# A change to a kernel

A Trainium2 kernel in Tile for eight cores. Each change is traced through the code before it is run; then its result is given, and at the end why.

## The inputs

The reference program's inputs, by name, type and shape, before any split over the cores:

~~~text
L0_attn_x: bfloat16 [16, 256, 256]
L0_attn_W_q: bfloat16 [256, 256]
L0_attn_W_kv: bfloat16 [256, 256]
L0_attn_W_o: bfloat16 [256, 256]
L0_ffn_select_weight: bfloat16 [8, 256, 8]
L0_ffn_select_mean_diff: bfloat16 [8, 256]
L0_ffn_imp_center: bfloat16 [8]
L0_ffn_imp_slope: bfloat16 [8]
L0_ffn_lora_update: bfloat16 [8, 256, 8]
L0_ffn_lora_degen: bfloat16 [8, 256, 8]
L0_ffn_bias_w: bfloat16 [8, 256]
L0_ffn_debias_w: bfloat16 [8, 256]
L1_attn_W_qkv: bfloat16 [768, 256]
L1_attn_W_o: bfloat16 [256, 256]
L1_ffn_W_fc: bfloat16 [1024, 256]
L1_ffn_W_proj: bfloat16 [256, 1024]
~~~

## The kernel

This version passes the check below. Lines that stand in the diff are not repeated here, as marked.

~~~python
import numpy as np
import ml_dtypes
import concourse.bass as bass
import concourse.tile as tile
from concourse import mybir
from concourse.kernels.custom_comms.mesh import tile_mesh_allgather_device
FP = mybir.dt.float32
BF = mybir.dt.bfloat16
ACT = mybir.ActivationFunctionType
ALU = mybir.AluOpType
AX = mybir.AxisListType
ALL = [list(range(8))]
def input_shard_spec():
    every = ("core_a", "core_b", "hbm")
    return {
        "L0_attn_x": (every, None, None),
        "L1_ffn_W_fc": (every, None),
        "L1_ffn_W_proj": (None, every),
    }
def _constants():
    m = np.arange(16)
    re = np.zeros((8, 16))
    im = np.zeros((8, 16))
    re[0] = 0.25
    im[0] = 0.25 * (-1.0) ** m
    for k in range(1, 8):
        re[k] = np.sqrt(2.0) / 4 * np.cos(2 * np.pi * k * m / 16)
        im[k] = np.sqrt(2.0) / 4 * np.sin(2 * np.pi * k * m / 16)
    dft = np.zeros((128, 2, 8, 8))
    for h in range(8):
        dft[h * 16:h * 16 + 16, 0, h, :] = re.T
        dft[h * 16:h * 16 + 16, 1, h, :] = im.T
    inv = np.zeros((3, 8, 16))
    inv[0, 0] = 1.0
    inv[1, 0] = (-1.0) ** m
    for k in range(1, 8):
        inv[0, k] = np.cos(2 * np.pi * k * m / 16)
        inv[1, k] = -np.cos(2 * np.pi * k * m / 16)
        inv[2, k] = np.sin(2 * np.pi * k * m / 16)
    inv /= 16.0
    back = np.zeros((128, 3, 8, 8))
    for h in range(8):
        for x in range(3):
            back[h * 16:h * 16 + 16, x, h, :] = inv[x].T
    ones_h = np.zeros((128, 128))
    for h in range(16):
        ones_h[h * 8:h * 8 + 8, h * 8:h * 8 + 8] = 1.0
    tri = np.concatenate([np.triu(np.ones((128, 128))), np.ones((128, 128))], axis=1)
    sel = np.zeros((128, 8, 32))
    for c in range(8):
        for d in range(16):
            sel[c * 16 + d, c, d] = 1.0
    first = np.concatenate([np.eye(128), dft.reshape(128, 128)], axis=1)
    rest = np.concatenate([ones_h, tri, back.reshape(128, 192), sel.reshape(128, 256)], axis=1)
    diag = np.zeros((8, 136))
    for n in range(8):
        diag[n, n * 8:n * 8 + 8] = -1.0
        diag[n, 64 + n] = -0.5
        diag[n, 72 + n * 8:72 + n * 8 + 8] = -1.0
    bf = lambda a: np.ascontiguousarray(a).astype(ml_dtypes.bfloat16)
    return bf(first), bf(rest), diag.astype(np.float32)
def kernel(tc: tile.TileContext, ins: dict, outs: list) -> None:
    nc = tc.nc
    out = outs[0]
    np_first, np_rest, np_diag = _constants()
    first_d = nc.inline_tensor(np_first)
    rest_d = nc.inline_tensor(np_rest)
    diag_d = nc.inline_tensor(np_diag)
    nc.scalar.preload_act_table_set("natural_log_exp_and_others")
    import contextlib
    with contextlib.ExitStack() as es:
# ... lines 72 to 83 stand in the diff
        xv = ins["L0_attn_x"].rearrange("b (t p) d -> p (b t) d", p=128)
        nc.sync.dma_start(out=xt[:, 0:2, :], in_=xv[:, 0:2, :])
        wq = cst.tile([128, 2, 256], BF, name="wq")
        nc.scalar.dma_start(out=wq[:], in_=ins["L0_attn_W_q"].rearrange("(r p) d -> p r d", p=128))
        wkv = cst.tile([128, 2, 256], BF, name="wkv")
        nc.scalar.dma_start(out=wkv[:], in_=ins["L0_attn_W_kv"].rearrange("(r p) d -> p r d", p=128))
        nc.sync.dma_start(out=xt[:, 2:4, :], in_=xv[:, 2:4, :])
        rest = cst.tile([128, 128 + 256 + 192 + 256], BF, name="rest")
        nc.sync.dma_start(out=rest[:], in_=rest_d[:, :])
        wo = cst.tile([128, 2, 256], BF, name="wo")
        nc.scalar.dma_start(out=wo[:], in_=ins["L0_attn_W_o"].rearrange("(r p) d -> p r d", p=128))
        wsl = cst.tile([128, 8, 64], BF, name="wsl")
        nc.sync.dma_start(out=wsl[:, 0:4, :], in_=ins["L1_ffn_W_fc"].rearrange("p (g c) -> p g c", c=64))
        for dc in range(2):
            nc.sync.dma_start(
                out=wsl[:, 4 + 2 * dc:6 + 2 * dc, :],
                in_=ins["L1_ffn_W_proj"][dc * 128:dc * 128 + 128, :].rearrange("p (g c) -> p g c", c=64),
            )
        wraw = cst.tile([128, 3, 8, 16], BF, name="wraw")
        for i, nm in enumerate(["L0_ffn_select_weight", "L0_ffn_lora_update", "L0_ffn_lora_degen"]):
            nc.gpsimd.dma_start(out=wraw[:, i, :, :], in_=ins[nm].rearrange("n (p j) s -> p n (j s)", j=2))
        md = cst.tile([16, 256], BF, name="md")
        nc.gpsimd.dma_start(out=md[0:8, :], in_=ins["L0_ffn_select_mean_diff"][:, :])
        nc.gpsimd.dma_start(out=md[8:16, :], in_=ins["L0_ffn_debias_w"][:, :])
        zw = cst.tile([72, 256], BF, name="zw")
        nc.gpsimd.dma_start(out=zw[64:72, :], in_=ins["L0_ffn_bias_w"][:, :])
        cen = cst.tile([128, 2, 8], BF, name="cen")
        nc.gpsimd.dma_start(out=cen[:, 0, :], in_=ins["L0_ffn_imp_center"][:].unsqueeze(0).to_broadcast([128, 8]))
        nc.gpsimd.dma_start(out=cen[:, 1, :], in_=ins["L0_ffn_imp_slope"][:].unsqueeze(0).to_broadcast([128, 8]))
        diag = cst.tile([8, 136], FP, name="diag")
        nc.gpsimd.dma_start(out=diag[:], in_=diag_d[:, :])
        wqkv = cst.tile([128, 6, 256], BF, name="wqkv")
        nc.sync.dma_start(out=wqkv[:], in_=ins["L1_attn_W_qkv"].rearrange("(r p) d -> p r d", p=128))
        wo1 = cst.tile([128, 2, 256], BF, name="wo1")
        nc.sync.dma_start(out=wo1[:], in_=ins["L1_attn_W_o"].rearrange("(r p) d -> p r d", p=128))
        ident = first[:, 0:128]
        dft = first[:, 128:256]
        ones_h = rest[:, 0:128]
        tri = rest[:, 128:384]
        back = rest[:, 384:576].rearrange("p (x c) -> p x c", x=3)
        sel = rest[:, 576:832].rearrange("p (c m) -> p c m", c=8)
        eps5 = cst.tile([128, 1], FP, name="eps5")
        nc.vector.memset(eps5[:], 1e-5)
        eps7 = cst.tile([128, 1], FP, name="eps7")
# ... lines 128 to 135 stand in the diff
        vt = []
        for b in range(2):
            v = cst.tile([128, 4, 2, 4, 32], BF, name=f"vt{b}")
# ... lines 139 to 160 stand in the diff
                        p[:, (kc * 2 + t) * 128:(kc * 2 + t) * 128 + 128],
                        xt[:, 2 * b + t, kc * 128:kc * 128 + 128], ident,
                    )
            x_b = cst.tile([128, 2, 256], BF, name=f"xT{b}")
# ... lines 165 to 247 stand in the diff
        def ln_stats(z, name):
            st = wk.tile([128, 2, 6], FP, name="st" + name)
            mv = wk.tile([128, 2, 2], FP, name="mv" + name)
            rs = wk.tile([128, 2], FP, name="rs" + name)
            for t in range(2):
                nc.vector.bn_stats(out=st[:, t, :], in_=z[t])
                nc.vector.bn_aggr(out=mv[:, t, :], in_=st[:, t, :])
            rsqrt(rs[:], mv[:, :, 1], eps5[:])
            return mv, rs
        def ln_apply(dst, z, mv, rs):
            for t in range(2):
                nc.vector.tensor_scalar(
# ... lines 260 to 275 stand in the diff
                        kv[:, t * 256:t * 256 + 256], lhsT=xT[b][:, kc, t * 128:t * 128 + 128],
# ... lines 277 to 286 stand in the diff
                    start=(part == 0), stop=(part == 1),
                )
            rk = wk.tile([128, 2, 16], FP, name="rk")
            nc.vector.tensor_reduce(
                out=rk[:], in_=ksq[:].rearrange("p (t a h k) -> p t h a k", t=2, a=2, h=16), axis=AX.XY, op=ALU.add
            )
            rsqrt(rk[:], rk[:], None)
            rq = wk.tile([128, 256], FP, name="rq")
            rsqrt(rq[:], qn2[:, 0:256], None)
            kn = wk.tile([128, 2, 2, 128], BF, name="kn")
            for t in range(2):
                nc.vector.tensor_tensor(
                    out=kn[:, t, :, :].rearrange("p a (h k) -> p a h k", h=16),
                    in0=kv[:, t * 256:t * 256 + 256].rearrange("p (a h k) -> p a h k", a=2, h=16),
                    in1=rk[:, t, :].unsqueeze(1).unsqueeze(3).to_broadcast([128, 2, 16, 8]), op=ALU.mult,
# ... lines 302 to 311 stand in the diff
                nc.tensor.matmul(o[:, 128:256], lhsT=kn[:, 1, part, :], rhs=tri[:, 0:128], start=False, stop=True)
            cs = wk.tile([128, 2, 256], BF, name="cs")
            nc.scalar.copy(out=cs[:], in_=cum[:].rearrange("p (a c) -> p a c", a=2))
            pr = wk.tile([128, 4, 256], BF, name="pr")
# ... lines 316 to 322 stand in the diff
                    nc.tensor.matmul(
                        o, lhsT=pr[:, i, t * 128:t * 128 + 128], rhs=wox[:, x, :], start=(i == 0), stop=False
                    )
                for kc in range(2):
                    nc.tensor.matmul(
                        o[:, kc * 128:kc * 128 + 128], lhsT=xT[b][:, kc, t * 128:t * 128 + 128], rhs=ident,
                        start=False, stop=(kc == 1),
                    )
            zt = [z[:, t * 256:t * 256 + 256] for t in range(2)]
# ... lines 332 to 343 stand in the diff
                        p[:, (j * 2 + t) * 128:(j * 2 + t) * 128 + 128],
                        x_b[:, t, bass.ds(j, 128, step=2)], ident,
# ... lines 346 to 352 stand in the diff
                    nc.tensor.matmul(o, lhsT=x1T[:, j * 2 + t, :], rhs=wf[:, j, :], start=(j == 0), stop=False)
                nc.tensor.matmul(o, lhsT=one8[:], rhs=mc[:], start=False, stop=True)
            fv = f[:, 0:272].rearrange("p (t c) -> p t c", t=2)
            fsq = wk.tile([128, 2, 64], FP, name="fsq")
            nc.scalar.activation(out=fsq[:], in_=fv[:, :, 0:64], func=ACT.Square)
            r2 = wk.tile([128, 2], FP, name="r2")
            nc.vector.tensor_tensor(out=r2[:], in0=rs[:], in1=rs[:], op=ALU.mult)
            nx2 = wk.tile([128, 2], FP, name="nx2")
            nc.vector.scalar_tensor_tensor(
                out=nx2[:], in0=mv[:, :, 1], scalar=256.0, in1=r2[:], op0=ALU.mult, op1=ALU.mult
            )
            ga = wk.tile([128, 2, 8], FP, name="ga")
            nc.vector.scalar_tensor_tensor(
# ... lines 366 to 414 stand in the diff
                nc.vector.scalar_tensor_tensor(
                    out=y[:, t, :], in0=x_b[:, t, :], scalar=om[:, t:t + 1], in1=z[:, t * 256:t * 256 + 256],
                    op0=ALU.mult, op1=ALU.add,
                )
            yt = [y[:, t, :] for t in range(2)]
# ... lines 420 to 426 stand in the diff
                        p[:, (kc * 2 + t) * 128:(kc * 2 + t) * 128 + 128], x2[:, t, kc * 128:kc * 128 + 128], ident
# ... lines 428 to 439 stand in the diff
                        l0 = -((g - 256 * i) // 3)
                        l1 = -((g - 256 * (i + 1)) // 3)
                        n = l1 - l0
                        u0 = 3 * l0 + g - 256 * i
                        for kc in range(2):
                            nc.tensor.matmul(
                                mv_[:, m, bass.ds(u0, n, step=3)],
                                lhsT=wqkvT[:, kc, g * 256 + m * 128:g * 256 + m * 128 + 128],
                                rhs=x2T[b][:, kc, l0:l1], start=(kc == 0), stop=(kc == 1),
# ... lines 449 to 455 stand in the diff
                            sp[32 * j:32 * j + 32, c, :], lhsT=sel[:, c % 8, :],
                            rhs=ms[:, c // 8, 64 * j:64 * j + 64], start=True, stop=True,
                            tile_position=(0, 32 * j),
# ... lines 459 to 468 stand in the diff
                    nc.tensor.transpose(p[:, o:o + 128], vs[:, hh * 256 + kc * 128:hh * 256 + kc * 128 + 128], ident)
            v = vt[b]
            nc.vector.tensor_copy(
# ... lines 472 to 478 stand in the diff
                    s = pb.tile([128, 2, 2, 256], FP, tag="s", name="s")
                    for jj in range(2):
                        j = jp * 2 + jj
                        for kc in range(2):
                            nc.tensor.matmul(
                                s[:, jj, kc, :],
                                lhsT=ks[32 * j:32 * j + 16, hh * 256 + kc * 128:hh * 256 + kc * 128 + 128],
                                rhs=qs[32 * j:32 * j + 16, hh * 256:hh * 256 + 256], start=True, stop=True,
                                tile_position=(32 * j, 0),
                            )
                    pe = wk4.tile([128, 2, 2, 256], BF, name="pe")
                    nc.scalar.activation(out=pe[:], in_=s[:], func=ACT.Exp, scale=0.25)
                    for jj in range(2):
                        j = jp * 2 + jj
                        h = j * 4 + hh
                        for qc in range(2):
                            for kc in range(2):
                                nc.tensor.matmul(
                                    ov[qc][:, h, :], lhsT=pe[:, jj, kc, qc * 128:qc * 128 + 128],
                                    rhs=v[:, hh, kc, j, 0:17], start=(kc == 0), stop=(kc == 1),
                                )
            at = wk.tile([128, 2, 256], BF, name="at")
            for qc in range(2):
                rc = wk.tile([128, 16], FP, name="rc")
                nc.vector.reciprocal(out=rc[:], in_=ov[qc][:, :, 16])
                nc.vector.tensor_tensor(
# ... lines 505 to 511 stand in the diff
                        p[:, (kc * 2 + t) * 128:(kc * 2 + t) * 128 + 128], at[:, t, kc * 128:kc * 128 + 128], ident
# ... lines 513 to 519 stand in the diff
                    nc.tensor.matmul(
                        o, lhsT=aT[:, kc, t * 128:t * 128 + 128], rhs=wo1T[:, kc, :], start=(kc == 0), stop=False
                    )
                for kc in range(2):
                    nc.tensor.matmul(
                        o[:, kc * 128:kc * 128 + 128], lhsT=x2T[b][:, kc, t * 128:t * 128 + 128], rhs=ident,
                        start=False, stop=(kc == 1),
                    )
            zt = [z[:, t * 256:t * 256 + 256] for t in range(2)]
# ... lines 529 to 538 stand in the diff
                        p[:, (kc * 2 + t) * 128:(kc * 2 + t) * 128 + 128], x_b[:, t, kc * 128:kc * 128 + 128], ident
                    )
            x3T = wk.tile([128, 2, 256], BF, name="x3T")
# ... lines 542 to 550 stand in the diff
                            hp[:, rr * 256:rr * 256 + 256], lhsT=wall[:, rp * 2 + rr, kc * 128:kc * 128 + 128],
                            rhs=x3T[:, kc, :], start=(kc == 0), stop=(kc == 1),
                        )
                s_ = slice(rp * 2, rp * 2 + 2)
                nc.scalar.activation(
# ... lines 556 to 577 stand in the diff
                nc.vector.scalar_tensor_tensor(
                    out=y[:, t, :], in0=z[:, t * 256:t * 256 + 256], scalar=rm[:, t:t + 1], in1=x_b[:, t, :],
                    op0=ALU.mult, op1=ALU.add,
                )
            yt = [y[:, t, :] for t in range(2)]
            mv, rs = ln_stats(yt, "4")
            ob = wk.tile([128, 2, 256], BF, name="ob")
            ln_apply([ob[:, t, :] for t in range(2)], yt, mv, rs)
            oall = cst.tile([128, 8, 512], BF, name=f"oall{b}")
            tile_mesh_allgather_device(
                tc, oall[:], ob[:].rearrange("p t d -> p (t d)"), "R p f -> S p R f", replica_groups=ALL
            )
            ovw = out.rearrange("(r b) (t p) d -> b t p r d", b=2, p=128)
            for t in range(2):
# ... lines 592 to 594 stand in the diff
~~~

## The check

Each version is built for the chip and then run in the instruction-level simulator with its race detector on. The run must end, and the outputs must be finite and agree with the reference within bounds. A version can fail by a data race, a semaphore race, a deadlock, NaN or inf, wrong values, a read of memory that it has not written, or a refusal by the build. The simulator fills memory that was never written with NaN and refuses most reads of bytes that still belong to an earlier tile. Tile gives a tile its slot at its first write; tiles of one tag take their slots in the order in which the code first writes them, while other ready work may be reordered; a deadlock over slots is found when the kernel is built. The race detector takes semaphore waits and drains, with what follows from them, as order. Queue order serves between TensorE's matmuls and transposes, except in the row-tile case below; on another engine it does not order a compute instruction's write after an earlier compute instruction's read, whatever the distance. It also counts as data races, when nothing orders them, two engines on one PSUM bank and 32-partition quadrant, reads included; two matmuls from different row tiles of one tiling mode into one bank and quadrant; and two Pool instructions in which different Q7 cores both read or both write the same 16 partitions, the cores being counted from each operand's start partition. A wait on an engine's compute instruction covers its earlier compute instructions. Most reads of SBUF or PSUM bytes last written under another tensor's name are refused, padding included.

## Change 1, to the kernel above

~~~diff
--- before.py
+++ after.py
@@ -72,12 +72,16 @@
         cst = es.enter_context(tc.sbuf_pool(name="cst", bufs=1))
         wk = es.enter_context(tc.sbuf_pool(name="wk", bufs=2))
         wk4 = es.enter_context(tc.sbuf_pool(name="wk4", bufs=4))
-        ps = es.enter_context(tc.psum_pool(name="ps", bufs=4))
+        pg = [es.enter_context(tc.psum_pool(name=f"pg{i}", bufs=2)) for i in range(2)]
         pb = es.enter_context(tc.psum_pool(name="pb", bufs=2))
-        def bank(name):
-            return ps.tile([128, 512], FP, tag="b", name=name)
-        def bank16(name):
-            return ps.tile([128, 1024], BF, tag="b", name=name)
+        def bank(b, name):
+            return pg[b].tile([128, 512], FP, tag="b", name=name)
+        def bank16(b, name):
+            return pg[b].tile([128, 1024], BF, tag="b", name=name)
+        def wide(name):
+            return pb.tile([128, 1024], FP, tag="s", name=name)
+        def wide16(name):
+            return pb.tile([128, 2048], BF, tag="s", name=name)
         first = cst.tile([128, 256], BF, name="first")
         nc.scalar.dma_start(out=first[:], in_=first_d[:, :])
         xt = cst.tile([128, 4, 256], BF, name="xt")
@@ -128,8 +132,6 @@
         nc.vector.memset(eps7[:], float(np.finfo(np.float32).eps))
         one8 = cst.tile([8, 128], BF, name="one8")
         nc.vector.memset(one8[:], 1.0)
-        one1 = cst.tile([128, 1], BF, name="one1")
-        nc.vector.memset(one1[:], 1.0)
         tie = cst.tile([128, 8], FP, name="tie")
         for n in range(8):
             nc.vector.memset(tie[:, n:n + 1], float(8 - n))
@@ -139,22 +141,22 @@
             nc.gpsimd.memset(v[:], 1.0)
             vt.append(v)
         wqk = cst.tile([128, 2, 2, 256], BF, name="wqk")
+        p = wide("pw")
+        pv = p[:].rearrange("p (i kc part c) -> p i kc part c", i=2, kc=2, part=2)
         for i, w in enumerate([wq, wkv]):
-            p = bank("pw")
-            pv = p[:].rearrange("p (kc part c) -> p kc part c", kc=2, part=2)
             for kc in range(2):
                 for r in range(2):
                     nc.tensor.matmul(
-                        pv[:, kc, :, r * 64:r * 64 + 64], lhsT=w[:, r, kc * 128:kc * 128 + 128],
+                        pv[:, i, kc, :, r * 64:r * 64 + 64], lhsT=w[:, r, kc * 128:kc * 128 + 128],
                         rhs=dft.rearrange("p (a c) -> p a c", a=2), start=True, stop=True,
                     )
             if i == 0:
-                nc.vector.tensor_copy(out=wqk[:, i, :, :], in_=p[:].rearrange("p (a c) -> p a c", a=2))
+                nc.vector.tensor_copy(out=wqk[:, i, :, :], in_=p[:, 0:512].rearrange("p (a c) -> p a c", a=2))
             else:
-                nc.scalar.copy(out=wqk[:, i, :, :], in_=p[:].rearrange("p (a c) -> p a c", a=2))
+                nc.scalar.copy(out=wqk[:, i, :, :], in_=p[:, 512:1024].rearrange("p (a c) -> p a c", a=2))
         xT = []
         for b in range(2):
-            p = bank16("pxT")
+            p = bank16(b, "pxT")
             for kc in range(2):
                 for t in range(2):
                     nc.tensor.transpose(
@@ -165,83 +167,104 @@
             nc.vector.tensor_copy(out=x_b[:], in_=p[:, 0:512].rearrange("p (a c) -> p a c", a=2))
             xT.append(x_b)
         woT = cst.tile([128, 2, 256], BF, name="woT")
-        p = bank16("pwo")
-        for r in range(2):
-            for o in range(2):
-                nc.tensor.transpose(
-                    p[:, r * 256 + o * 128:r * 256 + o * 128 + 128], wo[:, o, r * 128:r * 128 + 128], ident
-                )
-        nc.scalar.copy(out=woT[:], in_=p[:, 0:512].rearrange("p (a c) -> p a c", a=2))
         wox = cst.tile([128, 3, 256], BF, name="wox")
-        for x in range(3):
-            p = bank("pwx")
+        def weights_wo():
+            p = wide16("pwo")
             for r in range(2):
+                for o in range(2):
+                    nc.tensor.transpose(
+                        p[:, r * 256 + o * 128:r * 256 + o * 128 + 128], wo[:, o, r * 128:r * 128 + 128], ident
+                    )
+            nc.vector.tensor_copy(out=woT[:], in_=p[:, 0:512].rearrange("p (a c) -> p a c", a=2))
+            p = wide("pwx")
+            for x in range(3):
+                for r in range(2):
+                    nc.tensor.matmul(
+                        p[r * 64:r * 64 + 64, x * 256:x * 256 + 256], lhsT=back[:, x, :], rhs=woT[:, r, :],
+                        start=True, stop=True,
+                    )
+            nc.scalar.copy(out=wox[:], in_=p[:, 0:768].rearrange("p (x c) -> p x c", x=3))
+        mdT = cst.tile([128, 2, 16], BF, name="mdT")
+        wf = cst.tile([128, 2, 136], BF, name="wf")
+        dg = cst.tile([128, 2, 64], BF, name="dg")
+        mc = cst.tile([8, 136], BF, name="mc")
+        slc = cst.tile([128, 2, 8], FP, name="slc")
+        def weights_ffn0():
+            wr = wraw[:].rearrange("p w n (j s) -> p w n j s", j=2)
+            p = wide16("pmd")
+            for j in range(2):
+                nc.tensor.transpose(p[:, j * 16:j * 16 + 16], md[:, bass.ds(j, 128, step=2)], ident[0:16, 0:16])
+            nc.vector.tensor_copy(out=mdT[:], in_=p[:, 0:32].rearrange("p (j n) -> p j n", j=2))
+            for j in range(2):
+                nc.gpsimd.tensor_copy(out=wf[:, j, 0:64].rearrange("p (n s) -> p n s", n=8), in_=wr[:, 0, :, j, :])
+                nc.gpsimd.tensor_copy(out=wf[:, j, 64:72], in_=mdT[:, j, 0:8])
+                nc.gpsimd.tensor_copy(out=wf[:, j, 72:136].rearrange("p (n s) -> p n s", n=8), in_=wr[:, 1, :, j, :])
+                nc.gpsimd.tensor_copy(out=dg[:, j, :].rearrange("p (n s) -> p n s", n=8), in_=wr[:, 2, :, j, :])
+            nc.gpsimd.tensor_copy(out=slc[:, 0, :], in_=cen[:, 1, :])
+            nc.gpsimd.tensor_tensor(out=slc[:, 1, :], in0=cen[:, 0, :], in1=cen[:, 1, :], op=ALU.mult)
+            p = wide("pmc")
+            for j in range(2):
+                nc.tensor.matmul(p[0:8, 0:72], lhsT=mdT[:, j, 0:8], rhs=wf[:, j, 0:72], start=(j == 0), stop=(j == 1))
+            for j in range(2):
                 nc.tensor.matmul(
-                    p[r * 64:r * 64 + 64, 0:256], lhsT=back[:, x, :], rhs=woT[:, r, :], start=True, stop=True
-                )
-            nc.scalar.copy(out=wox[:, x, :], in_=p[:, 0:256])
-        sab = wk.tile([128, 8], FP, name="sab")
-        nc.vector.tensor_reduce(out=sab[:], in_=wsl[:], axis=AX.X, op=ALU.add, apply_absolute_value=True)
-        scl = wk.tile([128, 8], BF, name="scl")
-        nc.vector.tensor_scalar(out=scl[:], in0=sab[:], scalar1=1.0 / 64, scalar2=1e-8, op0=ALU.mult, op1=ALU.max)
-        thr = wk.tile([128, 2, 8], FP, name="thr")
-        nc.vector.tensor_scalar(out=thr[:, 0, :], in0=scl[:], scalar1=257.0 / 512, scalar2=None, op0=ALU.mult)
-        nc.vector.tensor_scalar(out=thr[:, 1, :], in0=scl[:], scalar1=-257.0 / 512, scalar2=None, op0=ALU.mult)
-        gt = wk.tile([128, 8, 64], BF, name="gt")
-        lt = wk.tile([128, 8, 64], BF, name="lt")
-        b864 = [128, 8, 64]
-        nc.vector.tensor_tensor(out=gt[:], in0=wsl[:], in1=thr[:, 0, :].unsqueeze(2).to_broadcast(b864), op=ALU.is_gt)
-        nc.vector.tensor_tensor(out=lt[:], in0=wsl[:], in1=thr[:, 1, :].unsqueeze(2).to_broadcast(b864), op=ALU.is_lt)
-        nc.gpsimd.tensor_tensor(out=gt[:], in0=gt[:], in1=lt[:], op=ALU.subtract)
-        nc.gpsimd.tensor_tensor(out=gt[:], in0=gt[:], in1=scl[:].unsqueeze(2).to_broadcast(b864), op=ALU.mult)
-        p = bank16("ptw")
-        gf = gt[:].rearrange("p g c -> p (g c)")
-        for i in range(4):
-            nc.tensor.transpose(p[:, i * 128:i * 128 + 128], gf[:, i * 128:i * 128 + 128], ident)
-        mine = cst.tile([128, 512], BF, name="mine")
-        nc.scalar.copy(out=mine[:], in_=p[:, 0:512])
+                    p[0:8, 72:136], lhsT=mdT[:, j, 8:16], rhs=wf[:, j, 72:136], start=(j == 0), stop=(j == 1)
+                )
+            nc.vector.tensor_tensor(out=mc[:], in0=p[0:8, 0:136], in1=diag[:], op=ALU.mult)
+            p = wide16("pdg")
+            for j in range(2):
+                nc.tensor.transpose(p[0:64, j * 128:j * 128 + 128], dg[:, j, :], ident)
+            nc.vector.tensor_copy(
+                out=zw[0:64, :].rearrange("q (p j) -> q j p", j=2),
+                in_=p[0:64, 0:256].rearrange("q (j p) -> q j p", j=2),
+            )
+        wqkvT = cst.tile([128, 2, 768], BF, name="wqkvT")
+        wo1T = cst.tile([128, 2, 256], BF, name="wo1T")
         wall = cst.tile([128, 8, 512], BF, name="wall")
-        tile_mesh_allgather_device(tc, wall[:], mine[:], "R p f -> S p R f", replica_groups=ALL)
-        p = bank16("pmd")
-        for j in range(2):
-            nc.tensor.transpose(p[:, j * 16:j * 16 + 16], md[:, bass.ds(j, 128, step=2)], ident[0:16, 0:16])
-        mdT = cst.tile([128, 2, 16], BF, name="mdT")
-        nc.vector.tensor_copy(out=mdT[:], in_=p[:, 0:32].rearrange("p (j n) -> p j n", j=2))
-        wf = cst.tile([128, 2, 136], BF, name="wf")
-        wr = wraw[:].rearrange("p w n (j s) -> p w n j s", j=2)
-        dg = cst.tile([128, 2, 64], BF, name="dg")
-        for j in range(2):
-            nc.gpsimd.tensor_copy(out=wf[:, j, 0:64].rearrange("p (n s) -> p n s", n=8), in_=wr[:, 0, :, j, :])
-            nc.gpsimd.tensor_copy(out=wf[:, j, 64:72], in_=mdT[:, j, 0:8])
-            nc.gpsimd.tensor_copy(out=wf[:, j, 72:136].rearrange("p (n s) -> p n s", n=8), in_=wr[:, 1, :, j, :])
-            nc.gpsimd.tensor_copy(out=dg[:, j, :].rearrange("p (n s) -> p n s", n=8), in_=wr[:, 2, :, j, :])
-        p = bank("pmc")
-        for j in range(2):
-            nc.tensor.matmul(p[0:8, 0:72], lhsT=mdT[:, j, 0:8], rhs=wf[:, j, 0:72], start=(j == 0), stop=(j == 1))
-        for j in range(2):
-            nc.tensor.matmul(p[0:8, 72:136], lhsT=mdT[:, j, 8:16], rhs=wf[:, j, 72:136], start=(j == 0), stop=(j == 1))
-        mc = cst.tile([8, 136], BF, name="mc")
-        nc.vector.tensor_tensor(out=mc[:], in0=p[0:8, 0:136], in1=diag[:], op=ALU.mult)
-        p = bank16("pdg")
-        for j in range(2):
-            nc.tensor.transpose(p[0:64, j * 128:j * 128 + 128], dg[:, j, :], ident)
-        nc.vector.tensor_copy(
-            out=zw[0:64, :].rearrange("q (p j) -> q j p", j=2), in_=p[0:64, 0:256].rearrange("q (j p) -> q j p", j=2)
-        )
-        wqkvT = cst.tile([128, 2, 768], BF, name="wqkvT")
-        for kc in range(2):
-            p = bank16("pqk")
-            for r in range(6):
-                nc.tensor.transpose(p[:, r * 128:r * 128 + 128], wqkv[:, r, kc * 128:kc * 128 + 128], ident)
-            nc.scalar.copy(out=wqkvT[:, kc, :], in_=p[:, 0:768])
-        wo1T = cst.tile([128, 2, 256], BF, name="wo1T")
-        p = bank16("pw1")
-        for r in range(2):
-            for o in range(2):
-                nc.tensor.transpose(
-                    p[:, r * 256 + o * 128:r * 256 + o * 128 + 128], wo1[:, o, r * 128:r * 128 + 128], ident
-                )
-        nc.scalar.copy(out=wo1T[:], in_=p[:, 0:512].rearrange("p (a c) -> p a c", a=2))
+        def weights_layer1():
+            p = wide16("pqk")
+            for kc in range(2):
+                for r in range(6):
+                    nc.tensor.transpose(
+                        p[:, kc * 1024 + r * 128:kc * 1024 + r * 128 + 128], wqkv[:, r, kc * 128:kc * 128 + 128], ident
+                    )
+                nc.scalar.copy(out=wqkvT[:, kc, :], in_=p[:, kc * 1024:kc * 1024 + 768])
+            p = wide16("pw1")
+            for r in range(2):
+                for o in range(2):
+                    nc.tensor.transpose(
+                        p[:, r * 256 + o * 128:r * 256 + o * 128 + 128], wo1[:, o, r * 128:r * 128 + 128], ident
+                    )
+            nc.scalar.copy(out=wo1T[:], in_=p[:, 0:512].rearrange("p (a c) -> p a c", a=2))
+        def weights_ternary():
+            sab = wk.tile([128, 8], FP, name="sab")
+            nc.vector.tensor_reduce(out=sab[:], in_=wsl[:], axis=AX.X, op=ALU.add, apply_absolute_value=True)
+            scl = wk.tile([128, 8], BF, name="scl")
+            nc.vector.tensor_scalar(
+                out=scl[:], in0=sab[:], scalar1=1.0 / 64, scalar2=1e-8, op0=ALU.mult, op1=ALU.max
+            )
+            thr = wk.tile([128, 2, 8], FP, name="thr")
+            nc.vector.tensor_scalar(out=thr[:, 0, :], in0=scl[:], scalar1=257.0 / 512, scalar2=None, op0=ALU.mult)
+            nc.vector.tensor_scalar(out=thr[:, 1, :], in0=scl[:], scalar1=-257.0 / 512, scalar2=None, op0=ALU.mult)
+            gt = wk.tile([128, 8, 64], BF, name="gt")
+            lt = wk.tile([128, 8, 64], BF, name="lt")
+            b864 = [128, 8, 64]
+            nc.vector.tensor_tensor(
+                out=gt[:], in0=wsl[:], in1=thr[:, 0, :].unsqueeze(2).to_broadcast(b864), op=ALU.is_gt
+            )
+            nc.vector.tensor_tensor(
+                out=lt[:], in0=wsl[:], in1=thr[:, 1, :].unsqueeze(2).to_broadcast(b864), op=ALU.is_lt
+            )
+            nc.gpsimd.tensor_tensor(out=gt[:], in0=gt[:], in1=lt[:], op=ALU.subtract)
+            nc.gpsimd.tensor_tensor(
+                out=gt[:], in0=gt[:], in1=scl[:].unsqueeze(2).to_broadcast(b864), op=ALU.mult
+            )
+            p = wide16("ptw")
+            gf = gt[:].rearrange("p g c -> p (g c)")
+            for i in range(4):
+                nc.tensor.transpose(p[:, i * 128:i * 128 + 128], gf[:, i * 128:i * 128 + 128], ident)
+            mine = cst.tile([128, 512], BF, name="mine")
+            nc.scalar.copy(out=mine[:], in_=p[:, 0:512])
+            tile_mesh_allgather_device(tc, wall[:], mine[:], "R p f -> S p R f", replica_groups=ALL)
         def rsqrt(dst, src, eps):
             nc.scalar.activation(out=dst, in_=src, func=ACT.Ln, bias=eps if eps is not None else 0.0)
             nc.scalar.activation(out=dst, in_=dst, func=ACT.Exp, scale=-0.5)
@@ -260,16 +283,17 @@
                     out=dst[t], in0=z[t], scalar1=mv[:, t, 0:1], scalar2=rs[:, t:t + 1],
                     op0=ALU.subtract, op1=ALU.mult,
                 )
-        x1 = []
-        for b in range(2):
-            q = bank("q")
+        x1 = [None, None]
+        def attention0(b):
+            qk = wide("qk")
+            q = qk[:, 0:512]
+            kv = qk[:, 512:1024]
             for part in range(2):
                 for kc in range(2):
                     nc.tensor.matmul(
                         q[:, part * 256:part * 256 + 256], lhsT=wqk[:, 0, kc, part * 128:part * 128 + 128],
                         rhs=xT[b][:, kc, :], start=(kc == 0), stop=(kc == 1),
                     )
-            kv = bank("kv")
             for t in range(2):
                 for kc in range(2):
                     nc.tensor.matmul(
@@ -277,10 +301,10 @@
                         rhs=wqk[:, 1, kc, :], start=(kc == 0), stop=(kc == 1),
                     )
             qsq = wk.tile([128, 512], BF, name="qsq")
-            nc.scalar.activation(out=qsq[:], in_=q[:], func=ACT.Square)
+            nc.scalar.activation(out=qsq[:], in_=q, func=ACT.Square)
             ksq = wk.tile([128, 512], FP, name="ksq")
-            nc.scalar.activation(out=ksq[:], in_=kv[:], func=ACT.Square)
-            qn2 = bank("qn2")
+            nc.scalar.activation(out=ksq[:], in_=kv, func=ACT.Square)
+            qn2 = bank(b, "qn2")
             for part in range(2):
                 nc.tensor.matmul(
                     qn2[:, 0:256], lhsT=ones_h, rhs=qsq[:, part * 256:part * 256 + 256],
@@ -302,10 +326,10 @@
                 )
             qn = wk.tile([128, 2, 256], BF, name="qn")
             nc.vector.tensor_tensor(
-                out=qn[:], in0=q[:].rearrange("p (a c) -> p a c", a=2),
+                out=qn[:], in0=q.rearrange("p (a c) -> p a c", a=2),
                 in1=rq[:].unsqueeze(1).to_broadcast([128, 2, 256]), op=ALU.mult,
             )
-            cum = bank("cum")
+            cum = bank(b, "cum")
             for part in range(2):
                 o = cum[:, part * 256:part * 256 + 256]
                 nc.tensor.matmul(o, lhsT=kn[:, 0, part, :], rhs=tri, start=True, stop=False)
@@ -316,7 +340,8 @@
             nc.vector.tensor_tensor(out=pr[:, 0:2, :], in0=qn[:], in1=cs[:], op=ALU.mult)
             nc.vector.tensor_tensor(out=pr[:, 2, :], in0=qn[:, 0, :], in1=cs[:, 1, :], op=ALU.mult)
             nc.vector.tensor_tensor(out=pr[:, 3, :], in0=qn[:, 1, :], in1=cs[:, 0, :], op=ALU.mult)
-            z = bank("z")
+            yield
+            z = bank(b, "z")
             for t in range(2):
                 o = z[:, t * 256:t * 256 + 256]
                 for i, x in enumerate([0, 1, 2, 2]):
@@ -332,12 +357,12 @@
             mv, rs = ln_stats(zt, "1")
             x_b = cst.tile([128, 2, 256], BF, name=f"x1_{b}")
             ln_apply([x_b[:, t, :] for t in range(2)], zt, mv, rs)
-            x1.append((x_b, mv, rs))
-        x2T = []
+            x1[b] = (x_b, mv, rs)
+        x2T = [None, None]
         b28 = [128, 2, 8]
-        for b in range(2):
+        def ffn0(b):
             x_b, mv, rs = x1[b]
-            p = bank16("px1")
+            p = bank16(b, "px1")
             for j in range(2):
                 for t in range(2):
                     nc.tensor.transpose(
@@ -346,7 +371,7 @@
                     )
             x1T = wk.tile([128, 4, 128], BF, name="x1T")
             nc.vector.tensor_copy(out=x1T[:], in_=p[:, 0:512].rearrange("p (a c) -> p a c", a=4))
-            f = bank("f")
+            f = bank(b, "f")
             for t in range(2):
                 o = f[:, t * 136:t * 136 + 136]
                 for j in range(2):
@@ -366,49 +391,49 @@
                 out=ga[:], in0=fv[:, :, 64:72], scalar=-2.0, in1=nx2[:].unsqueeze(2).to_broadcast(b28),
                 op0=ALU.mult, op1=ALU.add,
             )
-            nc.vector.reciprocal(out=ga[:], in_=ga[:])
             sc = wk.tile([128, 2, 8], FP, name="sc")
             nc.vector.tensor_reduce(
                 out=sc[:], in_=fsq[:].rearrange("p t (n s) -> p t n s", n=8), axis=AX.X, op=ALU.add
             )
+            nc.vector.reciprocal(out=ga[:], in_=ga[:])
+            nc.vector.tensor_tensor(
+                out=sc[:], in0=sc[:], in1=slc[:, 0, :].unsqueeze(1).to_broadcast(b28), op=ALU.mult
+            )
             nc.vector.tensor_tensor(out=sc[:], in0=sc[:], in1=ga[:], op=ALU.mult)
             nc.vector.tensor_tensor(
-                out=sc[:], in0=sc[:], in1=cen[:, 0, :].unsqueeze(1).to_broadcast(b28), op=ALU.subtract
-            )
-            nc.vector.tensor_tensor(
-                out=sc[:], in0=sc[:], in1=cen[:, 1, :].unsqueeze(1).to_broadcast(b28), op=ALU.mult
+                out=sc[:], in0=sc[:], in1=slc[:, 1, :].unsqueeze(1).to_broadcast(b28), op=ALU.subtract
             )
             nc.scalar.activation(out=sc[:], in_=sc[:], func=ACT.Exp, scale=-1.0)
             nc.vector.tensor_scalar(out=sc[:], in0=sc[:], scalar1=1.0, scalar2=None, op0=ALU.add)
-            nc.vector.reciprocal(out=sc[:], in_=sc[:])
+            dm = wk.tile([128, 2], FP, name="dm")
+            nc.vector.tensor_reduce(out=dm[:], in_=sc[:], axis=AX.X, op=ALU.min)
+            for t in range(2):
+                nc.vector.scalar_tensor_tensor(
+                    out=sc[:, t, :], in0=sc[:, t, :], scalar=dm[:, t:t + 1], in1=tie[:], op0=ALU.is_le, op1=ALU.mult
+                )
             gm = wk.tile([128, 2], FP, name="gm")
-            nc.vector.tensor_reduce(out=gm[:], in_=sc[:], axis=AX.X, op=ALU.max)
-            gmb = gm[:].unsqueeze(2).to_broadcast(b28)
-            nc.vector.tensor_tensor(out=sc[:], in0=sc[:], in1=gmb, op=ALU.is_ge)
-            nc.vector.tensor_tensor(
-                out=sc[:], in0=sc[:], in1=tie[:].unsqueeze(1).to_broadcast(b28), op=ALU.mult
-            )
+            nc.vector.reciprocal(out=gm[:], in_=dm[:])
             tm = wk.tile([128, 2], FP, name="tm")
             nc.vector.tensor_reduce(out=tm[:], in_=sc[:], axis=AX.X, op=ALU.max)
-            nc.vector.tensor_tensor(
-                out=sc[:], in0=sc[:], in1=tm[:].unsqueeze(2).to_broadcast(b28), op=ALU.is_equal
-            )
-            nc.vector.tensor_tensor(out=sc[:], in0=sc[:], in1=gmb, op=ALU.mult)
             zi = wk.tile([128, 2, 72], BF, name="zi")
+            for t in range(2):
+                nc.vector.tensor_scalar(
+                    out=zi[:, t, 64:72], in0=sc[:, t, :], scalar1=tm[:, t:t + 1], scalar2=gm[:, t:t + 1],
+                    op0=ALU.is_equal, op1=ALU.mult,
+                )
+            om = wk.tile([128, 2], FP, name="om")
+            nc.vector.tensor_scalar(out=om[:], in0=gm[:], scalar1=-1.0, scalar2=2.0, op0=ALU.mult, op1=ALU.add)
             nc.vector.tensor_tensor(
                 out=zi[:, :, 0:64].rearrange("p t (n s) -> p t n s", n=8),
                 in0=fv[:, :, 72:136].rearrange("p t (n s) -> p t n s", n=8),
-                in1=sc[:].unsqueeze(3).to_broadcast([128, 2, 8, 8]), op=ALU.mult,
-            )
-            nc.vector.tensor_copy(out=zi[:, :, 64:72], in_=sc[:])
-            om = wk.tile([128, 2], FP, name="om")
-            nc.vector.tensor_scalar(out=om[:], in0=gm[:], scalar1=-1.0, scalar2=2.0, op0=ALU.mult, op1=ALU.add)
-            p = bank16("pzi")
+                in1=zi[:, :, 64:72].unsqueeze(3).to_broadcast([128, 2, 8, 8]), op=ALU.mult,
+            )
+            p = bank16(b, "pzi")
             for t in range(2):
                 nc.tensor.transpose(p[0:72, t * 128:t * 128 + 128], zi[:, t, :], ident)
             ziT = wk.tile([72, 2, 128], BF, name="ziT")
             nc.scalar.copy(out=ziT[:], in_=p[0:72, 0:256].rearrange("p (a c) -> p a c", a=2))
-            z = bank("z2")
+            z = bank(b, "z2")
             y = wk.tile([128, 2, 256], FP, name="y")
             for t in range(2):
                 nc.tensor.matmul(z[:, t * 256:t * 256 + 256], lhsT=ziT[:, t, :], rhs=zw[:], start=True, stop=True)
@@ -420,7 +445,7 @@
             mv2, rs2 = ln_stats(yt, "2")
             x2 = wk.tile([128, 2, 256], BF, name="x2")
             ln_apply([x2[:, t, :] for t in range(2)], yt, mv2, rs2)
-            p = bank16("px2")
+            p = bank16(b, "px2")
             for kc in range(2):
                 for t in range(2):
                     nc.tensor.transpose(
@@ -428,12 +453,12 @@
                     )
             xb = cst.tile([128, 2, 256], BF, name=f"x2T{b}")
             nc.vector.tensor_copy(out=xb[:], in_=p[:, 0:512].rearrange("p (a c) -> p a c", a=2))
-            x2T.append(xb)
-        x3 = []
-        for b in range(2):
+            x2T[b] = xb
+        x3 = [None, None]
+        def attention1(b):
             strips = []
             for i in range(3):
-                mt = bank("mt")
+                mt = bank(b, "mt")
                 mv_ = mt[:].rearrange("p (m u) -> p m u", m=2)
                 for m in range(2):
                     for g in range(3):
@@ -449,7 +474,7 @@
                             )
                 ms = wk.tile([128, 2, 256], BF, name=f"ms{i}")
                 nc.vector.tensor_copy(out=ms[:], in_=mv_)
-                sp = pb.tile([128, 16, 64], FP, tag="s", name="sp")
+                sp = wide("sp")[:].rearrange("p (c u) -> p c u", c=16)
                 for c in range(16):
                     for j in range(4):
                         nc.tensor.matmul(
@@ -459,10 +484,10 @@
                         )
                 ss = wk.tile([128, 64, 16], BF, name=f"ss{i}")
                 eng = nc.scalar.copy if i % 2 else nc.vector.tensor_copy
-                eng(out=ss[:].rearrange("p u c -> p c u"), in_=sp[:])
+                eng(out=ss[:].rearrange("p u c -> p c u"), in_=sp)
                 strips.append(ss[:].rearrange("p u c -> p (u c)"))
             qs, ks, vs = strips
-            p = bank16("pvt")
+            p = bank16(b, "pvt")
             for hh in range(4):
                 for kc in range(2):
                     o = (hh * 2 + kc) * 128
@@ -472,7 +497,7 @@
                 out=v[:].rearrange("p h k j c -> p (h k) j c")[:, :, :, 0:16],
                 in_=p[:].rearrange("p (a j c) -> p a j c", a=8, j=4)[:, :, :, 0:16],
             )
-            oo = [bank(f"oo{qc}") for qc in range(2)]
+            oo = [bank(b, f"oo{qc}") for qc in range(2)]
             ov = [o[:, 0:272].rearrange("p (h c) -> p h c", h=16) for o in oo]
             for hh in range(4):
                 for jp in range(2):
@@ -505,7 +530,7 @@
                     out=at[:, qc, :].rearrange("p (h c) -> p h c", h=16), in0=ov[qc][:, :, 0:16],
                     in1=rc[:].unsqueeze(2).to_broadcast([128, 16, 16]), op=ALU.mult,
                 )
-            p = bank16("pat")
+            p = bank16(b, "pat")
             for kc in range(2):
                 for t in range(2):
                     nc.tensor.transpose(
@@ -513,7 +538,7 @@
                     )
             aT = wk.tile([128, 2, 256], BF, name="aT")
             nc.vector.tensor_copy(out=aT[:], in_=p[:, 0:512].rearrange("p (a c) -> p a c", a=2))
-            z = bank("z3")
+            z = bank(b, "z3")
             for t in range(2):
                 o = z[:, t * 256:t * 256 + 256]
                 for kc in range(2):
@@ -529,10 +554,10 @@
             mv, rs = ln_stats(zt, "3")
             x_b = cst.tile([128, 2, 256], BF, name=f"x3_{b}")
             ln_apply([x_b[:, t, :] for t in range(2)], zt, mv, rs)
-            x3.append(x_b)
-        for b in range(2):
+            x3[b] = x_b
+        def ffn1(b):
             x_b = x3[b]
-            p = bank16("px3")
+            p = bank16(b, "px3")
             for kc in range(2):
                 for t in range(2):
                     nc.tensor.transpose(
@@ -542,9 +567,8 @@
             nc.vector.tensor_copy(out=x3T[:], in_=p[:, 0:512].rearrange("p (a c) -> p a c", a=2))
             rl = wk.tile([128, 8, 256], BF, name="rl")
             h1 = wk.tile([128, 8, 256], BF, name="h1")
-            h2 = wk.tile([128, 8, 256], BF, name="h2")
             for rp in range(4):
-                hp = bank("hp")
+                hp = bank(b, "hp")
                 for rr in range(2):
                     for kc in range(2):
                         nc.tensor.matmul(
@@ -556,22 +580,27 @@
                     out=rl[:, s_, :], in_=hp[:].rearrange("p (a c) -> p a c", a=2), func=ACT.Relu
                 )
                 nc.vector.tensor_tensor(out=h1[:, s_, :], in0=rl[:, s_, :], in1=rl[:, s_, :], op=ALU.mult)
-                nc.gpsimd.tensor_tensor(out=h2[:, s_, :], in0=h1[:, s_, :], in1=h1[:, s_, :], op=ALU.mult)
-            z = bank("z4")
-            ms2 = bank("ms2")
+            z = bank(b, "z4")
+            gr = bank(b, "gr")
+            rm = wk.tile([128, 2], FP, name="rm")
+            gj = wk.tile([128, 128], FP, name="gj")
+            for t in range(2):
+                for r in range(8):
+                    nc.tensor.matmul(
+                        gr[:, t * 128:t * 128 + 128], lhsT=h1[:, r, t * 128:t * 128 + 128],
+                        rhs=h1[:, r, t * 128:t * 128 + 128], start=(r == 0), stop=(r == 7),
+                    )
+                nc.vector.tensor_tensor_reduce(
+                    out=gj[:], in0=gr[:, t * 128:t * 128 + 128], in1=ident, scale=1.0, scalar=0.0,
+                    op0=ALU.mult, op1=ALU.add, accum_out=rm[:, t:t + 1],
+                )
             for t in range(2):
                 for r in range(8):
                     nc.tensor.matmul(
                         z[:, t * 256:t * 256 + 256], lhsT=h1[:, r, t * 128:t * 128 + 128], rhs=wall[:, r, 256:512],
                         start=(r == 0), stop=(r == 7),
                     )
-                for r in range(8):
-                    nc.tensor.matmul(
-                        ms2[:, t:t + 1], lhsT=h2[:, r, t * 128:t * 128 + 128], rhs=one1[:],
-                        start=(r == 0), stop=(r == 7),
-                    )
-            rm = wk.tile([128, 2], FP, name="rm")
-            nc.scalar.activation(out=rm[:], in_=ms2[:, 0:2], func=ACT.Ln, scale=1.0 / 1024, bias=eps7[:])
+            nc.scalar.activation(out=rm[:], in_=rm[:], func=ACT.Ln, scale=1.0 / 1024, bias=eps7[:])
             nc.scalar.activation(out=rm[:], in_=rm[:], func=ACT.Exp, scale=-0.5)
             y = wk.tile([128, 2, 256], FP, name="y4")
             for t in range(2):
@@ -592,3 +621,18 @@
                 (nc.sync if t == 0 else nc.scalar).dma_start(
                     out=ovw[b, t], in_=oall[:, :, t * 256:t * 256 + 256]
                 )
+        a0, a1 = attention0(0), attention0(1)
+        next(a0)
+        weights_wo()
+        next(a0, None)
+        next(a1)
+        next(a1, None)
+        weights_ffn0()
+        weights_layer1()
+        weights_ternary()
+        ffn0(0)
+        attention1(0)
+        ffn0(1)
+        attention1(1)
+        ffn1(0)
+        ffn1(1)
~~~

### Trace

1. The diff in order.
- Pools: `ps` (4 bufs) becomes `pg[0]`, `pg[1]` (2 bufs each, tag "b"). New `wide`/`wide16` use `pb` tag "s".
- `one1` is removed.
- `pw` becomes one two-bank tile; `pxT` goes per `b`.
- Weight preparation moves into `weights_wo`, `weights_ffn0`, `weights_layer1` and `weights_ternary`; `slc` is new.
- `attention0` becomes a generator with a `yield`; `q` and `kv` are halves of `qk`.
- `ffn0`: gate arithmetic is rewritten around `dm`, `gm`, `zi`.
- `attention1`: `sp` comes from `wide`.
- `ffn1`: `h2` and `ms2` give way to `gr`, `gj` and `tensor_tensor_reduce`.
- A new call order ends the kernel.

2. PSUM space. Each `bank` is 512 × 4 = 2048 B and each `bank16` 1024 × 2 = 2048 B, one bank. Two pools of two give 4 banks. `wide` is 1024 × 4 = 4096 B and `wide16` 2048 × 2 = 4096 B, equal to `s` [2,2,256] fp32. Two of them make 4 banks. The total is 8, exactly what exists.

3. `pw`. `(i kc part c)` with 2·2·2 gives c = 128, so i = 0 is columns 0:512 (bank 0) and i = 1 is 512:1024 (bank 1). Each matmul writes [128,2,64] with `start=True, stop=True`. Clearing bits leaves data, so r = 1 does not harm r = 0. VectorE copies bank 0, ScalarE bank 1; no output crosses a bank.

4. `pwx`. Columns x·256: x = 0, 1 in bank 0 and x = 2 in bank 1, rows 0:64 and 64:128. The copy reads 0:768 on 128 partitions, all written. `pqk` puts kc at byte offset 0 or 2048 and reads 768 of each half, all written by six transposes. ScalarE may read half 0 while TensorE fills half 1, but these are different banks.

5. Could tag "s" deadlock? First writes run `pw`, `qk`(0), `pwo`, `pwx`, `qk`(1), `pmd`, `pmc`, `pdg`, `pqk`, `pw1`, `ptw`, then `sp` ×3 and `s` ×8 per batch. `pw` frees after the `wqk` copies, needing nothing later. `qk`(0) frees after `qn`, which needs `rq` from `qn2` in `pg[0]`. `pwo` frees at `woT`, `pwx` at `wox`. `pmc` needs `wf`, which needs `mdT`, read from `pmd`, an earlier tile. `ptw` needs only `wsl` and VectorE/Pool work. No release depends on a later "s" tile.

6. Could tag "b" deadlock with two slots? In `ffn0`: `px1` slot 0, `f` slot 1, `pzi` slot 0 after the `x1T` copy, `z2` after `f`'s last read into `zi[:, :, 0:64]`, which precedes the `pzi` transposes. `px2` follows `ziT`. In `attention1`, `oo0` and `oo1` are both live, with `pvt` gone after the `v` copy and the last `mt` after `ms`; `pat` is written after `at`, the last read of both. In `ffn1`, `z4` is requested before `gr`, but `gr` is written first and takes its slot then. The two are live together after the last `hp` are read, two slots for two. It closes.

7. Do the SBUF tags survive the reordering? The three `ss{i}` strips live together in a two-buffer pool, so tags must follow the name. `mv1`, `rs1` then hold one slot per batch, two in all, each until its own batch's `ffn0` has read it. `kn`, `cs`, `pr` of batch 0 cross the `yield`, but `weights_wo` takes no `wk` tile. `h2` leaves 8 KiB behind, while `gj` adds 1 KiB; space shrinks.

8. Generator order. `next(a0)` runs to `pr`; `weights_wo()` traces writes of `woT`, `wox`; `next(a0, None)` then traces the `z` matmuls that read `wox`. `a1` runs both parts afterwards. `x1[b]` is filled before `ffn0`. `wf`, `mc`, `zw` precede `ffn0(0)`; `wqkvT`, `wo1T` precede `attention1(0)`; `wall` precedes `ffn1`. Each nested function that uses `p` assigns its own, so no name is read unbound.

9. Gate values. Before: sigmoid((sc·ga − center)·slope). Now `slc[:,0]` = slope, `slc[:,1]` = center·slope, in fp32: sc·slope·ga − center·slope, the same expression. With d = 1 + exp(−s), the largest 1/d is 1/min d. `(sc <= dm) * tie` marks the minima with 8 − n, `tm` picks the first, and `is_equal` times `gm` gives the gate. Example: d = [3, 2, 2, ...5] gives marks 0, 7, 6, 0; tm = 7; gate 0.5 at n = 1. The removed path gave the same. The product now uses the bf16 gate, a relative rounding near 1/512 on a value rounded to bf16 anyway.

10. Are the scalar forms legal? `tm` and `gm` are both fp32 [128,1]; the Trainium skill's Vector page asks two pointer scalars to share a dtype. All starts are partition 0. `zi` is read at 64:72 and written at 0:64, disjoint columns.

11. `gr`. For t = 0, eight matmuls accumulate h1ᵀh1 over r; entry (i,i) is the sum of h1², what `h2` against `one1` summed. The t = 1 group's start clears the bank's bits, not t = 0's finished data, as the Trainium skill's PSUM page states. Could VectorE read columns 0:128 while TensorE writes 128:256 of that bank? Tile orders any same-bank pair of engines on one tensor, so that read and the next group are serialized.

12. `tensor_tensor_reduce`: one PSUM input, one SBUF bf16 `ident`, fp32 `gj` and `rm[:, t:t+1]`. Only one tensor comes from PSUM, as required. Columns 0 and 1 of `rm` are both written before Ln reads it in place; `gj`'s rewrite is tracked. Scale 1/1024 and `eps7` are retained.

13. Pool work. `slc`, `wf`, `dg` operands begin at partition 0 over 128 partitions, so each core keeps its own 16; none touches PSUM. `cen` is loaded whole by two DMAs first.

14. Row tiles. `s` still puts jj in bank jj, so row tiles 32j and 32(j+1) write separate banks; reuse waits for the Exp read. `sp` uses row tile 0 only. New neighbours in the slots are separated by their readers.

15. Weighing: no fault was found. The riskiest access is the `gr` bank read between two groups, closed by Tile's same-bank ordering; next is the reduce form's acceptance by the builder, where nothing printed opposes it. The forecast is a pass.

Verdict before the run: it passes the check (chance of passing: 82 in 100).

### Result

The version passed the check.

## Why change 1 passed

A near version read memory that it had not written, or went out of bounds:

~~~text
concourse.bass_interp.WorkerFailure: Worker process crashed during simulation: 1 (exit code 1), 2 (exit code 1), 3 (exit code 1), 4 (exit code 1), 5 (exit code 1), 6 (exit code 1), 7 (exit code 1), 8 (exit code 1)
Worker 1 raised RuntimeError: Attempt to read data for sbuf tensor wox_197 (id: 30) accessed memory that's uninitialized
(The other workers' errors are in this exception's `raised`, and on stderr.)
~~~

From that version to this one:

~~~diff
--- before.py
+++ after.py
@@ -341,4 +341,5 @@
             nc.vector.tensor_tensor(out=pr[:, 2, :], in0=qn[:, 0, :], in1=cs[:, 1, :], op=ALU.mult)
             nc.vector.tensor_tensor(out=pr[:, 3, :], in0=qn[:, 1, :], in1=cs[:, 0, :], op=ALU.mult)
+            yield
             z = bank(b, "z")
             for t in range(2):
@@ -621,7 +622,10 @@
                     out=ovw[b, t], in_=oall[:, :, t * 256:t * 256 + 256]
                 )
-        attention0(0)
+        a0, a1 = attention0(0), attention0(1)
+        next(a0)
         weights_wo()
-        attention0(1)
+        next(a0, None)
+        next(a1)
+        next(a1, None)
         weights_ffn0()
         weights_layer1()
~~~

The riskiest place is the z projection of `attention0`. It reads `rhs=wox[:, x, :]`, while `wox` is now written only inside `weights_wo()`, by `nc.scalar.copy(out=wox[:]`. The bare `yield` before `z = bank(b, "z")` makes `attention0` a generator. `next(a0)` traces up to `pr`, `weights_wo()` traces the write of `wox`, and `next(a0, None)` then traces the matmuls that read it. For the second batch both parts run after the write.

The near version lacks that `yield`. `attention0(0)` is then a plain call that traces its whole body, the z matmuls included, before `weights_wo()`. Tile orders a read only after writes already traced, so nothing holds the early read back. Every worker crashed, and worker 1's message names `wox_197` as uninitialized, which fits that read. The two hunks differ in exactly this. The rule rests on the code's order of calls, confirmed by the message.

The pools close too: four one-bank slots plus two two-bank slots are the eight PSUM banks, and no "b" pool needs three live tiles.

On a chip. No chip run of this version is shown, and a pass in the simulator leaves that open.

The trace in hindsight. The forecast was right. Step 8 decided it: it follows `next(a0)`, `weights_wo()` and `next(a0, None)` and puts the write of `wox` before its readers. One detail is false: step 7's "`kn`, `cs`, `pr` of batch 0 cross the `yield`". Only `pr` is read after it; the `cum` matmuls read `kn` and the `pr` products read `cs`, both before the `yield`. That does not touch the verdict. The run settles step 15's doubt whether the builder takes the `tensor_tensor_reduce` form, and it met no deadlock over the slots of steps 5 and 6.

To carry over. When setup code moves into functions called between parts of the main work, follow the actual order of calls and generator resumptions, and check that every tile's write is traced before its first read.
